# Separate staging buffer and reordered hi/lo split for the last feed-forward operand group of the final tile pair

A Trainium2 kernel in raw Bass, reviewed for correctness before it was run.

## The reference

~~~python
import numpy as np
import jax
import jax.numpy as jnp
def _softmax(x, axis=-1):
    return jax.nn.softmax(x, axis=axis)
def _gelu(x):
    return jax.nn.gelu(x, approximate=True)
def _silu(x):
    return jax.nn.silu(x)
def _sigmoid(x):
    return jax.nn.sigmoid(x)
def _layernorm(x, axis=-1, eps=1e-05):
    m = jnp.mean(x, axis=axis, keepdims=True)
    v = jnp.var(x, axis=axis, keepdims=True)
    return (x - m) / jnp.sqrt(v + eps)
def _scatter_add(tgt, idx, src, axis=0):
    return tgt.at[idx].add(src)
def _segment_sum(src, seg, n):
    return jax.ops.segment_sum(src, seg, n)
kernel_name = 'mk_flamingo_gated_d1_seqx_r2_0164e8'
def setup_inputs(seed: int=0):
    np.random.seed(seed)
    _w = jnp.asarray
    def _rec_inputs():
        import jax
        import jax.numpy as jnp
        _rk = jax.random.key(seed)
        x = -0.0003929 + 0.9999 * jax.random.normal(jax.random.fold_in(_rk, 1), (4, 2048, 512), jnp.float32)
        _lenS = 2048 - jax.random.randint(jax.random.fold_in(_rk, 7), (4,), 0, max(1, 2048 // 4) + 1, jnp.int32)
        _lenS2 = 77 - jax.random.randint(jax.random.fold_in(_rk, 8), (4,), 0, max(1, 77 // 4) + 1, jnp.int32)
        _ctx_768P = jax.random.normal(jax.random.fold_in(_rk, 11), (4, 16, 384), jnp.float32)
        _ctx_768c = jax.random.dirichlet(jax.random.fold_in(_rk, 511), 0.3 * jnp.ones((16,), jnp.float32), (4, 77))
        _ctx_768t = jnp.einsum('bsk,bkd->bsd', _ctx_768c, _ctx_768P)
        _ctx_768t = _ctx_768t * jax.lax.rsqrt(jnp.mean(jnp.square(_ctx_768t)) + 1e-12) * 0.953939
        ctx_768 = 2.09791e-05 + 1.00001 * (_ctx_768t + 0.3 * jax.random.normal(jax.random.fold_in(_rk, 611), (4, 77, 384), jnp.float32))
        _g = jax.random.normal(jax.random.fold_in(_rk, 9001), (2, 1), jnp.float32)
        _g = jnp.sign(_g) * jnp.maximum(jnp.abs(_g), 1.0) + (_g == 0) * 1.0
        g_xattn = _g[0]
        g_ffn = _g[1]
        return (x, ctx_768, g_xattn, g_ffn)
    x, ctx_768, g_xattn, g_ffn = _rec_inputs()
    def _L0_xattn_setup():
        import jax, jax.numpy as jnp
        import numpy as np
        HEADS = 16
        DIM_HEAD = 64
        SCALE = DIM_HEAD ** (-0.5)
        key = jax.random.key(seed)
        ks = jax.random.split(key, 7)
        B, SQ, SKV, QD, CD, ID = (4, 2048, 512, 512, 384, HEADS * DIM_HEAD)
        s = lambda d: 1.0 / np.sqrt(d)
        return {'x': jax.random.normal(ks[0], (B, SQ, QD), jnp.float32), 'context': jax.random.normal(ks[1], (B, SKV, CD), jnp.float32), 'Wq': jax.random.normal(ks[2], (QD, ID), jnp.float32) * s(QD), 'Wk': jax.random.normal(ks[3], (CD, ID), jnp.float32) * s(CD), 'Wv': jax.random.normal(ks[4], (CD, ID), jnp.float32) * s(CD), 'Wo': jax.random.normal(ks[5], (ID, QD), jnp.float32) * s(ID), 'bo': jnp.zeros((QD,), jnp.float32)}
    _L0_xattn_all = _L0_xattn_setup()
    _L0_xattn_in = {k: v for k, v in _L0_xattn_all.items() if k in ('Wq', 'Wk', 'Wv', 'Wo', 'bo')}
    del _L0_xattn_all
    def _L0_ffn_setup():
        import jax, jax.numpy as jnp
        import numpy as np
        NUM_OPS, B, T, D = (8, 8, 256, 512)
        key = jax.random.key(seed)
        k1, k2, k3, k4 = jax.random.split(key, 4)
        x = jax.random.normal(k1, (B, T, D), dtype=jnp.float32)
        W = jax.random.normal(k2, (NUM_OPS, D, D), dtype=jnp.float32) * 0.02
        b = jnp.zeros((NUM_OPS, D), dtype=jnp.float32)
        logits = 0.001 * jax.random.normal(k3, (NUM_OPS,), dtype=jnp.float32)
        u = jax.random.uniform(k4, (NUM_OPS,), dtype=jnp.float32, minval=1e-06, maxval=1.0 - 1e-06)
        return {'x': x, 'W': W, 'b': b, 'logits': logits, 'u': u}
    _L0_ffn_all = _L0_ffn_setup()
    _L0_ffn_in = {k: v for k, v in _L0_ffn_all.items() if k in ('W', 'b', 'logits', 'u')}
    del _L0_ffn_all
    return {'x': x, 'ctx_768': ctx_768, 'g_xattn': g_xattn, 'g_ffn': g_ffn, 'L0_xattn_Wq': _L0_xattn_in['Wq'], 'L0_xattn_Wk': _L0_xattn_in['Wk'], 'L0_xattn_Wv': _L0_xattn_in['Wv'], 'L0_xattn_Wo': _L0_xattn_in['Wo'], 'L0_xattn_bo': _L0_xattn_in['bo'], 'L0_ffn_W': _L0_ffn_in['W'], 'L0_ffn_b': _L0_ffn_in['b'], 'L0_ffn_logits': _L0_ffn_in['logits'], 'L0_ffn_u': _L0_ffn_in['u']}
def reference(x, ctx_768, g_xattn, g_ffn, L0_xattn_Wq, L0_xattn_Wk, L0_xattn_Wv, L0_xattn_Wo, L0_xattn_bo, L0_ffn_W, L0_ffn_b, L0_ffn_logits, L0_ffn_u):
    import jax
    import jax.numpy as jnp
    def _L0_xattn_ref(x, context, Wq, Wk, Wv, Wo, bo):
        import jax, jax.numpy as jnp
        import numpy as np
        HEADS = 16
        DIM_HEAD = 64
        SCALE = DIM_HEAD ** (-0.5)
        b, sq, _ = x.shape
        def split_heads(t):
            return t.reshape(b, -1, HEADS, DIM_HEAD).transpose(0, 2, 1, 3)
        q = split_heads(x @ Wq)
        k = split_heads(context @ Wk)
        v = split_heads(context @ Wv)
        sim = jnp.einsum('bhid,bhjd->bhij', q, k) * SCALE
        attn = jax.nn.softmax(sim, axis=-1)
        out = jnp.einsum('bhij,bhjd->bhid', attn, v)
        out = out.transpose(0, 2, 1, 3).reshape(b, sq, HEADS * DIM_HEAD)
        return out @ Wo + bo
    def _L0_ffn_ref(x, W, b, logits, u):
        import jax, jax.numpy as jnp
        import numpy as np
        NUM_OPS, B, T, D = (8, 8, 256, 512)
        gumbel = -jnp.log(-jnp.log(u))
        idx = jnp.argmax(jax.nn.log_softmax(logits) + gumbel)
        out = jnp.einsum('btd,de->bte', x, W[idx]) + b[idx]
        return out
    x = x + jnp.tanh(g_xattn[0]) * _L0_xattn_ref(_layernorm(x, axis=-1), ctx_768, L0_xattn_Wq, L0_xattn_Wk, L0_xattn_Wv, L0_xattn_Wo, L0_xattn_bo)
    x = x + jnp.tanh(g_ffn[0]) * _L0_ffn_ref(_layernorm(x, axis=-1), L0_ffn_W, L0_ffn_b, L0_ffn_logits, L0_ffn_u)
    return x
_drawn_inputs = setup_inputs
def setup_inputs(seed=0):
    import zlib
    import numpy as np
    out = dict(_drawn_inputs(seed))
    spreads = {'L0_xattn_bo': (0.0, 0.1), 'L0_ffn_b': (0.0, 0.1)}
    factors = {}
    for name, (base, spread) in spreads.items():
        noise = np.random.default_rng([zlib.crc32(name.encode()), seed]).standard_normal(out[name].shape)
        drawn = base * np.exp(spread * noise) if base else spread * noise
        out[name] = jnp.asarray(drawn.astype(out[name].dtype))
    for name, factor in factors.items():
        out[name] = (out[name] * factor).astype(out[name].dtype)
    return out
~~~

## The kernel before

This version passed the check below.

Parts that the change does not touch are left out, as marked.

~~~python
from contextlib import ExitStack
import concourse.bass as bass
from concourse import mybir
ALU = mybir.AluOpType
ACT = mybir.ActivationFunctionType
AX = mybir.AxisListType
F32 = mybir.dt.float32
F16 = mybir.dt.float16
U32 = mybir.dt.uint32
P = 128
HEADS = 16
DH = 64
EPS = 1e-5
FOLD_BITS = 7
XN_BITS = 8
PROB_BITS = 14
WF_BITS = 12
FLOOR = 1e-15
def flamingo_layer(nc, x, ctx_in, g_xattn, g_ffn, wq, wk, wv, wo, bo, ffn_w, ffn_b, logits, u, out):
    B, SQ, D = x.shape
    _, J, CD = ctx_in.shape
    ID = HEADS * DH
    HJ = HEADS * J
    NOPS = ffn_w.shape[0]
    KT = D // P
    CT = CD // P
    HP = ID // P
    BJ = B * J
    NQ = SQ // P
    NC = -(-HJ // P)
    PW = 2 * J
    CORE = DH
    REST = J - CORE
    MAIN = HEADS * CORE // P
    BODY = (NC - 1) * P
    TAIL = HJ - BODY
    TH = TAIL // 2
    LOW = NC * P
    KEYS = 2 * NC * P
    SIDE = 4 * P
    FOURS = HP // 2
    assert BODY == (MAIN + 1) * P and TAIL % 2 == 0 and TAIL + TH <= P
    HB = 512 // J
    BANKS = [(h, min(h + HB, HEADS)) for h in range(0, HEADS, HB)]
    NT = B * NQ
    RING = 2 * B
    FIRST = 6
    LOOPS = (NT - 2 - FIRST) // RING
    HD = D // 2
    PAIRS = NT // 2 - 1
    PRODUCTS = 7
    assert B == 4 and D == 512 and len(BANKS) == 3 and (NT - 2 - FIRST) % RING == 0
    with ExitStack() as stack:
        def sb(name, shape, dt=F32):
            return stack.enter_context(nc.sbuf_tensor(name, shape, dt))
        def sem(name):
            return stack.enter_context(nc.semaphore(name))
        class Carve:
            def __init__(self, base):
                self.base, self.at = base, 0
            def take(self, words):
                self.at += words
                return self.base[:, self.at - words:self.at]
        A_WORDS = B * HJ
# ... lines 65 to 80 left out
        MAIN_WORDS = B * 2 * MAIN * D // 2
# ... lines 82 to 92 left out
        c.at = RING * D
        xT = c.take(D)
        bo_split = xT.bitcast(F16).rearrange("p (s n) -> p s n", s=2)
        xT = xT.bitcast(F16).rearrange("p (s k n) -> p s k n", s=2, k=KT)
        room_b = c.take(D)
        xs = c.take(D).bitcast(F16).rearrange("p (s n) -> p s n", s=2)
        folds = c.at
        probs = c.take(HJ)
        xn_late = at(folds - HD, D)
        ps = c.take(KEYS // 2).bitcast(F16)
        pT = c.take(KEYS // 2).bitcast(F16).rearrange("p (c n) -> p c n", n=P)
        wf_split = c.take(PRODUCTS * D).bitcast(F16).rearrange("p (m s k n) -> p m s k n", m=PRODUCTS, s=2, k=2)
        x2T_at = c.at
        x2T = c.take(PRODUCTS * HD).bitcast(F16)
        x2s = c.take(D).bitcast(F16)
        room_a = c.take(D)
        room_c = c.take(HD)
        bias = c.take(D)
        assert c.at == 16592
        ident = bias[:, 0:P]
        xT_second = xr[:, RING - 1, :].bitcast(F16).rearrange("p (s k n) -> p s k n", s=2, k=KT)
        pT_last = fold_area[:, 0:KEYS // 2].bitcast(F16).rearrange("p (c n) -> p c n", n=P)
        c = Carve(fold_area)
        c.at = A_WORDS
        lone_stage = [c.take(D).bitcast(F16).rearrange("p (s n) -> p s n", s=2) for _ in range(2)]
        lone_turned = [c.take(D).bitcast(F16).rearrange("p (s j k n) -> p s j k n", s=2, j=2, k=2) for _ in range(2)]
        corner_raw = c.take(D).rearrange("p (k n) -> p k n", k=2)
        corner_split = c.take(D).bitcast(F16).rearrange("p (s k n) -> p s k n", s=2, k=2)
        wf_raw = at(x2T_at, KT * D).rearrange("p (k n) -> p k n", k=KT)
        wf_quarter = [[wf_raw[:, 2 * r:2 * r + 2, n * HD:(n + 1) * HD] for n in range(2)] for r in range(2)]
        wf_sum = [room.rearrange("p (k n) -> p k n", k=2) for room in (xr[:, RING - 2, :], xr[:, RING - 1, :], room_b)]
        c = Carve(work)
        c.at = folds
        kT = c.take(HP * BJ).rearrange("p (h n) -> p h n", h=HP)
        wqT = c.take(HP * D).rearrange("p (h n) -> p h n", h=HP)
        k_stage = [c.take(2 * BJ).rearrange("p (e n) -> p e n", e=2),
                   at(D + HP * BJ, 2 * BJ).rearrange("p (e n) -> p e n", e=2)]
        assert c.at <= x2T_at and D + HP * BJ + 2 * BJ <= RING * D
        free = x2T_at + KT * D
        v_stage = [at(start, 2 * D).rearrange("p (e n) -> p e n", e=2) for start in (x2T_at, free)]
        side_stage = [at(start, B * HEADS * REST).rearrange("p (b n) -> p b n", b=B) for start in (x2T_at + 2 * D, free)]
        assert free + 2 * D <= 16592 - D and 2 * D + B * HEADS * REST <= KT * D
        pick_area = sb("pick_area", [P, 88])
        pick, pick_idx = pick_area[0:1, 0:80], pick_area[0:1, 80:88].bitcast(U32)
# ... lines 137 to 139 left out
        VV, WO, KK, WQ, WF = range(5)
        FROM = [0, 6, 11, 16, 19]
        PARTS = [5, 4, 4, 2, 1]
# ... lines 143 to 157 left out
        banks = stack.enter_context(nc.psum_tensor("banks", [P, 8, 512], F32))
        S_BANKS = 4
# ... lines 160 to 198 left out
        o_done, x2_ready, x2_stats, x2_var, ve2_ready, x2_rstd, x2n_ready, x2b_ready = (
            sem("o_done"), sem("x2_ready"), sem("x2_stats"), sem("x2_var"), sem("ve2_ready"), sem("x2_rstd"), sem("x2n_ready"), sem("x2b_ready"))
        x2_summed, x2_hi, x2_lo, x2T_turned = sem("x2_summed"), sem("x2_hi"), sem("x2_lo"), sem("x2T_turned")
        f_done, f_added, out_ready = sem("f_done"), sem("f_added"), sem("out_ready")
        x2_lone_hi, x2_lone_lo, f_lone = sem("x2_lone_hi"), sem("x2_lone_lo"), sem("f_lone")
# ... lines 204 to 208 left out
        def valid(o):
            return not isinstance(o, int) or 0 <= o < NT // RING
        def nth(o, m, per=1):
            return o * (RING * per) + m * per
        def nth_pair(o, m, per=1):
            return o * (RING // 2 * per) + m // 2 * per
        def number(o, m):
            return o * RING + m if isinstance(o, int) else None
        def is_tile(o, m, *n):
            return number(o, m) in n
        def positive(o, m, back):
            return not isinstance(o, int) or o * RING + m - back >= 0
        def paired(o, m):
            return not isinstance(o, int) or 0 <= o * RING + m < 2 * PAIRS
        def rows_of(o, m):
            return m % B, bass.ds((o * 2 + m // B) * P, P)
        GROUPS = 4
        def group_place(g):
            start = 2 * g * 2 * HD
            count = 1 if g == 3 else 2
            return x2T[:, start:start + count * 2 * HD].rearrange("p (s j k n) -> p s j k n", s=2, j=count, k=2)
        def group_stage(g):
            return x2s[:, 0:2 * (HD if g == 3 else D)].rearrange("p (s n) -> p s n", s=2)
        def operand(i):
            g, j = ((0, 0), (0, 1), (2, 0), (1, 0), (3, 0), (1, 1), (2, 1))[i]
            return group_place(g)[:, :, j]
        def lone_bank(n, half):
            return banks[:, 2 * (n - 2 * PAIRS) + half, 0:HD]
        AS_LOADED, AS_SUMMED = (0, 1, 6), (4, 3, 2, 5)
        def xn_place(o, m):
            return room_b if is_tile(o, m, 0, 1) else xn_late
        def xT_place(o, m):
            return xT_second if is_tile(o, m, 1) else xT
        PIECES = [(0, 2), (2, 3)]
        EARLY = BANKS[1][1] * CORE // P
        def turned_early(o, m):
            return is_tile(o, m, 0, NT - 1)
# ... lines 246 to 260 left out
        UNITS = KT * HP
        VALUES = B * FOURS
        ROUND = [0, 4, 6, 2]
        STAGED_VALUES = [3, 6, 9, 12, 14]
        STAGED_KEYS = [3, 7, 11, 15, 19, 23, 25]
        V_PIECES = [(0, 2), (2, 4), (4, 8)]
        V_GROUPS = [(0, 2), (2, 4), (4, 6), (6, 7), (7, 8)]
        PROJECT, REMAINDER, VALUE, SPREAD, TURN, KEY, PASS = range(7)
        VISITS = [(PROJECT, 0), (PROJECT, 1), (PROJECT, 2), (REMAINDER, 0), (VALUE, 0), (PROJECT, 3), (REMAINDER, 1), (VALUE, 1),
# ... lines 270 to 284 left out
        LAST_FOLDED = (1, 2, 3, 0)
# ... lines 286 to 299 left out
        def pair_banks(first):
            return banks[:, first:first + 2, 0:BJ].rearrange("p e (b j) -> p e b j", b=B)
        def pair_of_stage(stage):
            return stage.rearrange("p e (b j) -> p e b j", b=B)
        def pair_of_heads(k, s, h):
# ... lines 305 to 316 left out
        def by_rest(ap):
            return ap.rearrange("p (h n) -> p h n", n=REST)
        def low(lo, value, scale, hi):
            return nc.vector.scalar_tensor_tensor(out=lo, in0=value, scalar=scale, in1=hi, op0=ALU.mult, op1=ALU.subtract)
        @block.sync
        def _(sp):
# ... lines 323 to 325 left out
            sp.dma_start(pick[0:1, 8:8 + NOPS], u.rearrange("(a n) -> a n", a=1)).then_inc(small_loaded, 16)
            sp.dma_start(room_b, bo.rearrange("(a n) -> a n", a=1).to_broadcast([P, D])).then_inc(bo_loaded, 16)
            for n in range(4):
                rows = slice(n * HP // 4, (n + 1) * HP // 4)
# ... lines 330 to 341 left out
                sp.wait_ge(semaphore, count)
                sp.sem_inc(turn_due, 1)
            def turn_x(o1, m1):
                due(x_lo, nth(o1, m1) + 1)
                if positive(o1, m1, 1) and not is_tile(o1, m1, 1):
                    due(s_done, nth(o1, m1, len(BANKS)))
                sp.dma_start_transpose(xT_place(o1, m1).rearrange("p s k n -> p (s k) n"),
                                       xs.rearrange("p s n -> p (s n)")).then_inc(xT_turned, 16)
            def load_x(ol, ml):
                if positive(ol, ml, RING):
                    sp.wait_ge(out_stored[ml], nth(ol, 0, 16) // RING if isinstance(ol, int) else ol * 16)
                if is_tile(ol, ml, RING - 1):
                    sp.wait_ge(xT_turned, 32)
                batch, rows = rows_of(ol, ml)
                sp.dma_start(xr[:, ml, :], x[batch, rows, :]).then_inc(x_loaded[ml], 16)
            def turn_group(g):
                sp.dma_start_transpose(group_place(g).rearrange("p s j k n -> p (s j k) n"),
                                       group_stage(g).rearrange("p s n -> p (s n)")).then_inc(x2T_turned, 16)
            sp.wait_ge(pads_set, 1)
            for t in range(KT):
                sp.wait_ge(side_lo, 4 * (t + 1))
                sp.dma_start_transpose(vw_side[:, t].rearrange("p b c n -> p (b c) n"),
                                       sides[:, t].rearrange("p b n -> p (b n)")).then_inc(side_turned, 16)
            sp.wait_ge(bo_ready, 3)
            sp.wait_ge(side_turned, 16 * KT)
            for b in range(B):
                for s in range(2):
                    sp.dma_start(vw_side[TAIL + TH:TAIL + TH + 1, :, b, 2 * s + 1, :],
                                 bo_split[0:1, s, :].rearrange("p (t n) -> p t n", t=KT)).then_inc(bo_set, 16)
            sp.wait_ge(v_folded, 4 * VALUES)
            sp.dma_start(xr[:, 1, :], x[1, 0:P, :]).then_inc(x_loaded[1], 16)
            sp.wait_ge(bo_set, 16 * 2 * B)
            turn_x(0, 0)
# ... lines 375 to 379 left out
            def step(o, m):
                o1, m1 = tile(o, m, 1)
                if m % 2 == 0:
                    ended = tile(o, m, -6)
                    if valid(ended[0]) and paired(*ended) and not is_tile(o, m, NT):
                        store_pair(*ended)
                    pair = tile(o, m, -4)
                    if valid(pair[0]) and paired(*pair):
                        due(x2_lo, nth_pair(*pair, GROUPS) + 3)
                        if positive(*pair, 2):
                            due(f_done, nth_pair(*pair, PRODUCTS))
                        turn_group(2)
                    for lag in (2, 3):
                        ol, ml = tile(o, m, lag)
                        if valid(ol):
                            load_x(ol, ml)
                    if valid(o1) and not is_tile(o, m, 0):
                        turn_x(o1, m1)
                    if is_tile(o, m, NT):
                        turn_lone(NT - 2)
                    if valid(pair[0]) and paired(*pair):
                        due(x2_lo, nth_pair(*pair, GROUPS) + 4)
                        turn_group(3)
                else:
                    pair = tile(o, m, -3)
                    if valid(pair[0]) and paired(*pair):
                        due(x2_lo, nth_pair(*pair, GROUPS) + 1)
                        if positive(*pair, 2):
                            due(f_done, nth_pair(*pair, PRODUCTS) - PRODUCTS + 2)
                        turn_group(0)
                    if valid(o1):
                        turn_x(o1, m1)
                    if valid(pair[0]) and paired(*pair):
                        due(x2_lo, nth_pair(*pair, GROUPS) + 2)
                        if positive(*pair, 2):
                            due(f_done, nth_pair(*pair, PRODUCTS) - PRODUCTS + 6)
                        turn_group(1)
                if is_tile(o, m, NT - 1):
                    sp.wait_ge(s_done, len(BANKS) * NT)
                    sp.dma_start(corner_raw, ffn_w[bass.ds(op, 1), 0:HD, HD:D].rearrange("o (k p) n -> p (o k) n", p=P)).then_inc(corner_loaded, 16)
                if valid(o):
                    turned = probs_place(o, m)
                    early = turned_early(o, m)
                    if not positive(o, m, 1):
                        sp.wait_ge(pad_zeroed, 2)
                    elif not early:
                        due(o_done, nth(o, m))
                    if is_tile(o, m, 1):
# ... lines 428 to 451 left out
            def turn_lone(n):
                place, stage = lone_turned[n - 2 * PAIRS], lone_stage[n - 2 * PAIRS]
                due(x2_lone_hi, n - 2 * PAIRS + 1)
                sp.dma_start_transpose(place[:, 0].rearrange("p j k n -> p (j k) n"), stage[:, 0, :]).then_inc(x2T_high[n - 2 * PAIRS], 16)
                due(x2_lone_lo, n - 2 * PAIRS + 1)
                sp.dma_start_transpose(place[:, 1].rearrange("p j k n -> p (j k) n"), stage[:, 1, :]).then_inc(x2T_low[n - 2 * PAIRS], 16)
            def store_lone(n):
                o, m = tile(0, 0, n)
# ... lines 460 to 472 left out
        def _(pool):
# ... lines 474 to 493 left out
            def side_split(t):
                value, side = side_stage[t % 2], sides[:, t]
                pool.wait_ge(side_staged, 2 * (t + 1))
                nc.gpsimd.tensor_copy(side[:, :, 0:P + TAIL], value).then_inc(side_hi, 1)
                pool.wait_ge(side_hi, t + 1)
                nc.gpsimd.tensor_tensor(side[:, :, 2 * P:3 * P], value[:, :, 0:P], side[:, :, 0:P], ALU.subtract).then_inc(side_lo, 1)
                for n, at in enumerate((P + TAIL, 3 * P + TAIL)):
                    half = slice(P + n * TH, P + (n + 1) * TH)
                    nc.gpsimd.tensor_tensor(side[:, :, at:at + TH], value[:, :, half], side[:, :, half], ALU.subtract).then_inc(side_lo, 1)
                nc.gpsimd.tensor_copy(side[:, :, 3 * P:3 * P + TAIL], side[:, :, P:P + TAIL]).then_inc(side_lo, 1)
            def value_split(n):
                m = staged_before(n)
                value = v_stage[m % 2]
                pool.wait_ge(v_staged, m + 1)
                nc.gpsimd.tensor_copy(value_chunks(n, 0), value).then_inc(v_stage_hi, 1)
                pool.wait_ge(v_stage_hi, m + 1)
                nc.gpsimd.tensor_tensor(value_chunks(n, 1), value, value_chunks(n, 0), ALU.subtract).then_inc(v_stage_lo, 1)
            def key_split(v):
                k, h = key_unit(v)
                n = key_staged_before(v)
                value = pair_of_stage(k_stage[n % 2])
                pool.wait_ge(k_staged, n + 1)
                nc.gpsimd.tensor_copy(pair_of_heads(k, 0, h), value).then_inc(k_stage_hi, 1)
                pool.wait_ge(k_stage_hi, n + 1)
                nc.gpsimd.tensor_tensor(pair_of_heads(k, 1, h), value, pair_of_heads(k, 0, h), ALU.subtract).then_inc(k_stage_lo, 1)
            for kind, n in VISITS:
                if kind == REMAINDER:
# ... lines 521 to 547 left out
            def step(o, m):
# ... lines 549 to 557 left out
                if valid(o2) and m % 2 == 1 and paired(o2, m2):
                    pair = nth_pair(o2, m2, GROUPS)
                    left, right = slice(0, HD), slice(HD, D)
                    if positive(o2, m2, 2):
                        pool.wait_ge(x2_lo, pair)
                    nc.gpsimd.tensor_tensor(room_c, room_b[:, left], room_b[:, right], ALU.add).then_inc(x2_summed, 1)
                    pool.wait_ge(x2_summed, pair + 1)
                    nc.gpsimd.tensor_tensor(room_b[:, left], room_a[:, left], room_b[:, left], ALU.subtract).then_inc(x2_summed, 1)
                    pool.wait_ge(x2_summed, pair + 2)
                    pool.wait_ge(x2_lo, pair + 1)
                    nc.gpsimd.tensor_tensor(room_a[:, left], room_c, room_a[:, left], ALU.subtract).then_inc(x2_summed, 1)
                    pool.wait_ge(x2_summed, pair + 3)
                    nc.gpsimd.tensor_tensor(room_a[:, right], room_a[:, right], room_a[:, left], ALU.subtract).then_inc(x2_summed, 1)
                if valid(o2):
                    if is_tile(o2, m2, 0):
# ... lines 573 to 582 left out
        def _(act):
# ... lines 584 to 596 left out
            act.wait_ge(pick_step, 5)
            nc.scalar.activation(pick[0:1, 48:56], pick[0:1, 40:48], ACT.Ln, scale=-1.0).then_inc(pick_step, 1)
            act.wait_ge(gates_loaded, 32)
            nc.scalar.activation(gates, gate_in, ACT.Tanh).then_inc(gate_ready, 1)
            def x_normalized(o1, m1):
                act.wait_ge(x_rstd, nth(o1, m1, 2) + 2)
                if not is_tile(o1, m1, 0, 1):
                    act.wait_ge(xT_turned, nth(o1, m1, 16))
                    act.wait_ge(p_lo, nth(o1, m1, 4) - 4)
                nc.scalar.activation(xn_place(o1, m1), xr[:, m1, :], ACT.Identity, bias=nm1, scale=rstd1).then_inc(xn_ready, 1)
            def x_high(o1, m1):
                act.wait_ge(xn_ready, nth(o1, m1) + 1)
                if positive(o1, m1, 1):
                    act.wait_ge(xT_turned, nth(o1, m1, 16))
                nc.scalar.activation(xs[:, 0, :], xn_place(o1, m1), ACT.Copy, scale=2.0 ** XN_BITS).then_inc(x_hi, 1)
            for h0, h1 in V_GROUPS:
                act.wait_ge(v_done, h1)
# ... lines 614 to 620 left out
            act.wait_ge(v_copied, len(V_GROUPS))
            nc.scalar.activation(vT[:, 5:HP, :], vT[:, 5:HP, :], ACT.Copy, scale=scale_v).then_inc(v_scaled_end, 1)
            def side_copied(t):
                act.wait_ge(side_done, 2 * (t + 1))
# ... lines 625 to 628 left out
                for e in range(2):
                    place = side_stage[t % 2].rearrange("p b (i e m) -> p b i e m", i=FOURS, e=2)[:, :, :, e, :]
                    value = banks[:, pair_of(REMAINDER, t) + e, 0:B * HP * REST].rearrange("p (b i m) -> p b i m", b=B, i=FOURS)
                    nc.scalar.copy(place, value).then_inc(side_staged, 1)
            def value_high(n):
                first = pair_of(VALUE, n)
# ... lines 635 to 657 left out
            def copy_q(n):
                first = pair_of(TURN, n)
                act.wait_ge(wqT_done, 2 * n + 2)
                act.wait_ge(scale_q_ready, 1)
                nc.scalar.activation(wqT[:, 2 * n:2 * n + 2, :], banks[:, first:first + 2, :], ACT.Copy, scale=scale_q).then_inc(wqT_copied[n % 2], 1)
            for kind, n in VISITS:
                if kind == PROJECT and n > 0:
# ... lines 665 to 678 left out
            def exponentials(o, m, k):
# ... lines 680 to 684 left out
                for h in range(h0, h1):
                    nc.scalar.activation(probs_of(h, h + 1), s_bank(m, k)[:, (h - h0) * J:(h - h0 + 1) * J], ACT.Exp,
                                         bias=nmx[:, h:h + 1], scale=exp_scale, accum_out=sums[:, h:h + 1]).then_inc(exp_done, 1)
            def probs_high(o, m, n):
                h0, h1 = heads_of(PIECES[n])
                act.wait_ge(p_ready, nth(o, m, 2) + n + 1)
                if not positive(o, m, 1):
                    act.wait_ge(pad_zeroed, 2)
                elif n == 0:
                    act.wait_ge(pT_turned, nth(o, m, 16))
                    if is_tile(o, m, 1):
                        for part_turned in pT_parts:
                            act.wait_ge(part_turned, 16)
                values = by_head(probs_of(h0, h1))
                nc.scalar.activation(by_core(ps[:, h0 * CORE:h1 * CORE]), values[:, :, 0:CORE], ACT.Copy,
                                     scale=2.0 ** PROB_BITS).then_inc(p_hi, 1)
                nc.scalar.activation(by_rest(ps[:, MAIN * P + h0 * REST:MAIN * P + h1 * REST]), values[:, :, CORE:J], ACT.Copy,
                                     scale=2.0 ** PROB_BITS).then_inc(p_hi, 1)
            def group_high(g, value):
                nc.scalar.activation(group_stage(g)[:, 0, :], value, ACT.Copy, scale=2.0 ** XN_BITS).then_inc(x2_hi, 1)
            def group_high_of(o, m, g):
                if positive(o, m, 2) or g > 0:
                    act.wait_ge(x2T_turned, nth_pair(o, m, 16 * GROUPS) + 16 * g)
                if g == 0:
                    act.wait_ge(x2n_ready, nth(o, m) + 1)
                    if is_tile(o, m, 0):
                        act.wait_ge(wf_lo, PRODUCTS)
                    group_high(0, room_a)
                elif g == 1:
                    act.wait_ge(x2n_ready, nth(o, m) + 2)
                    act.wait_ge(x2_summed, nth_pair(o, m, GROUPS) + 2)
                    group_high(1, room_b)
                elif g == 2:
                    act.wait_ge(x2_summed, nth_pair(o, m, GROUPS) + 4)
                    group_high(2, room_a)
                else:
                    group_high(3, room_c)
            def lone_high(n):
                act.wait_ge(x2n_ready, n + 1)
                nc.scalar.activation(lone_stage[n - 2 * PAIRS][:, 0, :], room_b if n % 2 else room_a, ACT.Copy,
                                     scale=2.0 ** XN_BITS).then_inc(x2_lone_hi, 1)
            def corner_high():
                act.wait_ge(corner_loaded, 16)
                nc.scalar.activation(corner_split[:, 0], corner_raw, ACT.Copy, scale=scale_f).then_inc(corner_hi, 1)
            def weights_high(places):
                (b11, b12), (b21, b22) = wf_quarter
                t1, t2, t4 = wf_sum
                act.wait_ge(scale_f_ready, 1)
                act.wait_ge(wf_again, 16)
                for i in places:
                    if i == 4:
                        act.wait_ge(wf_summed, 4)
                    part = (b11, b21, t2, b12, t1, t4, b22)[i]
                    nc.scalar.activation(wf_split[:, i, 0], part, ACT.Copy, scale=scale_f).then_inc(wf_hi, 1)
            def step(o, m):
                o1, m1 = tile(o, m, 1)
# ... lines 741 to 744 left out
                if valid(o1):
                    x_normalized(o1, m1)
                    x_high(o1, m1)
                if grouped:
                    group_high_of(*pair, 2 if m % 2 == 0 else 0)
                if valid(o):
                    exponentials(o, m, 0)
                    exponentials(o, m, 1)
                if is_tile(o, m, 2):
                    act.wait_ge(bias_loaded, 16)
                    act.wait_ge(gate_ready, 1)
                    nc.scalar.activation(bias, bias, ACT.Copy, scale=gates[:, 1:2]).then_inc(bias_ready, 1)
                if grouped:
                    if is_tile(o, m, NT):
                        corner_high()
                        lone_high(NT - 2)
                    group_high_of(*pair, 3 if m % 2 == 0 else 1)
                if valid(o):
                    exponentials(o, m, 2)
                    probs_high(o, m, 0)
                    probs_high(o, m, 1)
                    act.wait_ge(p_hi, nth(o, m, 4) + 4)
                    nc.scalar.copy(ps.rearrange("p (s n) -> p s n", s=2)[:, :, HJ:HJ + TH],
                                   ps[:, BODY:HJ].rearrange("p (s n) -> p s n", s=2)).then_inc(p_tail, 1)
                if is_tile(o, m, 0):
                    weights_high(AS_LOADED)
                if is_tile(o, m, 1):
                    weights_high(AS_SUMMED)
            steps(act, step)
        @block.vector
        def _(dve):
            draw_logits, shifted_logits = pick[0:1, 0:8], pick[0:1, 16:24]
# ... lines 777 to 806 left out
            def x_low(o1, m1):
                dve.wait_ge(x_hi, nth(o1, m1) + 1)
                low(xs[:, 1, :], xn_place(o1, m1), 2.0 ** XN_BITS, xs[:, 0, :]).then_inc(x_lo, 1)
            def value_part(n):
                dve.wait_ge(v_copied, n + 1)
# ... lines 812 to 820 left out
            dve.wait_ge(bo_loaded, 16)
            nc.vector.tensor_reduce(bo_scale, room_b, AX.X, ALU.max, apply_absolute_value=True).then_inc(bo_parts, 1)
            dve.wait_ge(bo_parts, 1)
            nc.vector.tensor_scalar(bo_scale, bo_scale, FLOOR, None, ALU.max).then_inc(bo_parts, 1)
# ... lines 825 to 883 left out
            key_part(1)
            nc.vector.tensor_scalar(room_b, room_b, scale_v, None, ALU.mult).then_inc(bo_ready, 1)
            dve.wait_ge(bo_ready, 1)
            nc.vector.tensor_copy(bo_split[0:1, 0, :], room_b[0:1, :]).then_inc(bo_ready, 1)
            dve.wait_ge(bo_ready, 2)
            nc.vector.tensor_tensor(bo_split[0:1, 1, :], room_b[0:1, :], bo_split[0:1, 0, :], ALU.subtract).then_inc(bo_ready, 1)
            for kind, n in VISITS:
                if kind == VALUE:
# ... lines 892 to 927 left out
            NB = len(BANKS)
# ... lines 929 to 941 left out
            def probs_low(o, m, n):
# ... lines 943 to 946 left out
                cols = slice(h0 * CORE, h1 * CORE)
                low(by_core(lo[:, cols]), values[:, :, 0:CORE], 2.0 ** PROB_BITS, by_core(hi[:, cols])).then_inc(p_lo, 1)
                cols = slice(MAIN * P + h0 * REST, MAIN * P + h1 * REST)
                low(by_rest(lo[:, cols]), values[:, :, CORE:J], 2.0 ** PROB_BITS, by_rest(hi[:, cols])).then_inc(p_lo, 1)
            def attention_sum(o, m):
                dve.wait_ge(o_done, nth(o, m) + 1)
                if not positive(o, m, 1):
                    dve.wait_ge(o_scale_ready, 2)
                nc.vector.scalar_tensor_tensor(out=xr[:, m, :], in0=o_ps, scalar=o_scale, in1=xr[:, m, :],
                                               op0=ALU.mult, op1=ALU.add).then_inc(x2_ready, 1)
                dve.wait_ge(x2_ready, nth(o, m) + 1)
                nc.vector.bn_stats(bn2, xr[:, m, :]).then_inc(x2_stats, 1)
            def x2_variance(o, m):
                nc.vector.bn_aggr(mv2, bn2).then_inc(x2_var, 1)
            def x2_normalized(o, m):
                dve.wait_ge(x2_rstd, nth(o, m) + 1)
                if m % 2 == 1 and not positive(o, m, 2):
                    dve.wait_ge(wf_lo, PRODUCTS)
                elif positive(o, m, 2):
                    dve.wait_ge(x2_lo, nth_pair(o, m, GROUPS) - (1 if m % 2 == 0 else 2))
                nc.vector.tensor_scalar(room_b if m % 2 else room_a, xr[:, m, :], mv2[:, 0:1], rstd2, ALU.subtract, ALU.mult).then_inc(x2n_ready, 1)
            def group_low(g, value):
                low(group_stage(g)[:, 1, :], value, 2.0 ** XN_BITS, group_stage(g)[:, 0, :]).then_inc(x2_lo, 1)
            def group_low_of(o, m, g):
                dve.wait_ge(x2_hi, nth_pair(o, m, GROUPS) + g + 1)
                group_low(g, (room_a, room_b, room_a, room_c)[g])
            def lone_low(n):
                dve.wait_ge(x2_lone_hi, n - 2 * PAIRS + 1)
                low(lone_stage[n - 2 * PAIRS][:, 1, :], room_b if n % 2 else room_a, 2.0 ** XN_BITS,
                    lone_stage[n - 2 * PAIRS][:, 0, :]).then_inc(x2_lone_lo, 1)
            def corner_low():
                dve.wait_ge(corner_hi, 1)
                nc.vector.scalar_tensor_tensor(out=corner_split[:, 1], in0=corner_raw, scalar=scale_f, in1=corner_split[:, 0],
                                               op0=ALU.mult, op1=ALU.subtract).then_inc(corner_lo, 1)
            def added(o, m, i):
                part = (chain, side_sum, chain, cross, chain, cross, chain)[i]
                ends = is_tile(o, m, NT - 4)
                done = ((3, 1, 4, 2, 5, 6, 7) if ends else (1, 2, 3, 4, 5, 6, 7))[i]
                tile_half = (0, 0, 1, 1, 1, 1, 0)[i]
                cols = (slice(0, HD), slice(0, HD), slice(0, HD), slice(HD, D), slice(HD, D), slice(0, HD), slice(HD, D))[i]
                half = xr[:, m + tile_half, cols]
                dve.wait_ge(f_done, nth_pair(o, m, PRODUCTS) + done)
                if i == 0:
                    dve.wait_ge(x2b_ready, nth(o, m) + 2)
                    if not positive(o, m, 2):
                        dve.wait_ge(f_scale_ready, 1)
                if i in (1, 5):
# ... lines 994 to 997 left out
            def lone_output(n, half):
                o, m = tile(0, 0, n)
                cols = slice(half * HD, (half + 1) * HD)
                dve.wait_ge(f_lone, 2 * (n - 2 * PAIRS) + half + 1)
                dve.wait_ge(x2b_ready, n + 1)
# ... lines 1003 to 1006 left out
                t1, t2, t4 = wf_sum
                for n, i in enumerate(places):
                    part = (b11, b21, t2, b12, t1, t4, b22)[i]
                    dve.wait_ge(wf_hi, highs + n + 1)
                    nc.vector.scalar_tensor_tensor(out=wf_split[:, i, 1], in0=part, scalar=scale_f, in1=wf_split[:, i, 0],
                                                   op0=ALU.mult, op1=ALU.subtract).then_inc(wf_lo, 1)
            def last_steps():
                pair, left, last = tile(0, 0, NT - 4), tile(0, 0, NT - 2), tile(0, 0, NT - 1)
                added(*tile(0, 0, NT - 6), 6)
                dve.wait_ge(x2_stats, NT - 1)
                x2_variance(*left)
                group_low_of(*pair, 2)
                x2_normalized(*left)
                corner_low()
                lone_low(NT - 2)
                for i in (0, 1, 3):
                    added(*pair, i)
                group_low_of(*pair, 3)
                attention_sum(*last)
                dve.wait_ge(x2_stats, NT)
                x2_variance(*last)
                added(*pair, 2)
                x2_normalized(*last)
                lone_low(NT - 1)
                added(*pair, 4)
                lone_output(NT - 2, 0)
                lone_output(NT - 2, 1)
                added(*pair, 5)
                added(*pair, 6)
                lone_output(NT - 1, 0)
                lone_output(NT - 1, 1)
            def step(o, m):
                if is_tile(o, m, NT):
# ... lines 1040 to 1101 left out
        def _(pe):
            def split_products(ps, lhs, rhs, first, last, onto=False):
                for n, (l, r) in enumerate(((0, 0), (0, 1), (1, 0))):
                    mm = nc.tensor.matmul(ps, lhs(l), rhs(r), start=first and n == 0, stop=last and n == 2, skip_group_check=onto)
# ... lines 1106 to 1294 left out
            def product(o, m, i):
# ... lines 1296 to 1299 left out
                if ends and i in (1, 3):
                    pe.wait_ge(f_added, pair - PRODUCTS + 6)
                    pe.wait_ge(x2T_turned, nth_pair(o, m, 16 * GROUPS) + (16 if i == 1 else 32))
                if i == 0:
                    if not positive(o, m, 2):
                        pe.wait_ge(wf_lo, PRODUCTS)
                    else:
                        pe.wait_ge(f_added, pair)
                    pe.wait_ge(x2T_turned, nth_pair(o, m, 16 * GROUPS) + 16)
                if i == 2:
                    pe.wait_ge(x2T_turned, nth_pair(o, m, 16 * GROUPS) + 48)
                if i == 4:
                    pe.wait_ge(x2T_turned, nth_pair(o, m, 16 * GROUPS) + 64)
                if i in (2, 4, 5, 6):
                    pe.wait_ge(f_added, pair + {2: 1, 4: 4 if ends else 3, 5: 4, 6: 5}[i])
# ... lines 1315 to 1367 left out
_INS = ["x", "ctx_768", "g_xattn", "g_ffn", "L0_xattn_Wq", "L0_xattn_Wk", "L0_xattn_Wv", "L0_xattn_Wo", "L0_xattn_bo",
        "L0_ffn_W", "L0_ffn_b", "L0_ffn_logits", "L0_ffn_u"]
def kernel(**inputs):
# ... lines 1371 to 1376 left out
    for name in _INS:
        a = np.ascontiguousarray(inputs[name])
        arrays[f"in_{name}"] = a
        args.append(nc.dram_tensor(f"in_{name}", a.shape, mb.dt.from_np(a.dtype), kind="ExternalInput").ap())
    shape = inputs["x"].shape
    args.append(nc.dram_tensor("out_0", shape, mb.dt.float32, kind="ExternalOutput").ap())
# ... lines 1383 to 1386 left out
~~~

## The change

The tail of the kernel is bound by a chain: group 3 of the last pair must wait until group 2's transpose has drained the shared stage `x2s`. The change gives that one group its own 256-word stage, `last_group`, carved from the fold area, which is dead once the last scores are done. The scalar engine can then write the high half without waiting for group 2's transpose. Group 3's high and low halves also move earlier, the high half ahead of the lone tile's and the low half ahead of the pair's first additions, so its transpose can be issued sooner.

~~~diff
--- before.py
+++ after.py
@@ -117,8 +117,9 @@
         lone_stage = [c.take(D).bitcast(F16).rearrange("p (s n) -> p s n", s=2) for _ in range(2)]
         lone_turned = [c.take(D).bitcast(F16).rearrange("p (s j k n) -> p s j k n", s=2, j=2, k=2) for _ in range(2)]
         corner_raw = c.take(D).rearrange("p (k n) -> p k n", k=2)
         corner_split = c.take(D).bitcast(F16).rearrange("p (s k n) -> p s k n", s=2, k=2)
+        last_group = c.take(HD).bitcast(F16).rearrange("p (s n) -> p s n", s=2)
         wf_raw = at(x2T_at, KT * D).rearrange("p (k n) -> p k n", k=KT)
         wf_quarter = [[wf_raw[:, 2 * r:2 * r + 2, n * HD:(n + 1) * HD] for n in range(2)] for r in range(2)]
         wf_sum = [room.rearrange("p (k n) -> p k n", k=2) for room in (xr[:, RING - 2, :], xr[:, RING - 1, :], room_b)]
         c = Carve(work)
@@ -226,9 +227,11 @@
         def group_place(g):
             start = 2 * g * 2 * HD
             count = 1 if g == 3 else 2
             return x2T[:, start:start + count * 2 * HD].rearrange("p (s j k n) -> p s j k n", s=2, j=count, k=2)
-        def group_stage(g):
+        def group_stage(g, last=False):
+            if last:
+                return last_group
             return x2s[:, 0:2 * (HD if g == 3 else D)].rearrange("p (s n) -> p s n", s=2)
         def operand(i):
             g, j = ((0, 0), (0, 1), (2, 0), (1, 0), (3, 0), (1, 1), (2, 1))[i]
             return group_place(g)[:, :, j]
@@ -353,11 +356,11 @@
                 if is_tile(ol, ml, RING - 1):
                     sp.wait_ge(xT_turned, 32)
                 batch, rows = rows_of(ol, ml)
                 sp.dma_start(xr[:, ml, :], x[batch, rows, :]).then_inc(x_loaded[ml], 16)
-            def turn_group(g):
+            def turn_group(g, last=False):
                 sp.dma_start_transpose(group_place(g).rearrange("p s j k n -> p (s j k) n"),
-                                       group_stage(g).rearrange("p s n -> p (s n)")).then_inc(x2T_turned, 16)
+                                       group_stage(g, last).rearrange("p s n -> p (s n)")).then_inc(x2T_turned, 16)
             sp.wait_ge(pads_set, 1)
             for t in range(KT):
                 sp.wait_ge(side_lo, 4 * (t + 1))
                 sp.dma_start_transpose(vw_side[:, t].rearrange("p b c n -> p (b c) n"),
@@ -398,9 +401,9 @@
                     if is_tile(o, m, NT):
                         turn_lone(NT - 2)
                     if valid(pair[0]) and paired(*pair):
                         due(x2_lo, nth_pair(*pair, GROUPS) + 4)
-                        turn_group(3)
+                        turn_group(3, is_tile(o, m, NT))
                 else:
                     pair = tile(o, m, -3)
                     if valid(pair[0]) and paired(*pair):
                         due(x2_lo, nth_pair(*pair, GROUPS) + 1)
@@ -699,12 +702,13 @@
                 nc.scalar.activation(by_core(ps[:, h0 * CORE:h1 * CORE]), values[:, :, 0:CORE], ACT.Copy,
                                      scale=2.0 ** PROB_BITS).then_inc(p_hi, 1)
                 nc.scalar.activation(by_rest(ps[:, MAIN * P + h0 * REST:MAIN * P + h1 * REST]), values[:, :, CORE:J], ACT.Copy,
                                      scale=2.0 ** PROB_BITS).then_inc(p_hi, 1)
-            def group_high(g, value):
-                nc.scalar.activation(group_stage(g)[:, 0, :], value, ACT.Copy, scale=2.0 ** XN_BITS).then_inc(x2_hi, 1)
+            def group_high(g, value, last=False):
+                nc.scalar.activation(group_stage(g, last)[:, 0, :], value, ACT.Copy, scale=2.0 ** XN_BITS).then_inc(x2_hi, 1)
             def group_high_of(o, m, g):
-                if positive(o, m, 2) or g > 0:
+                last = g == 3 and is_tile(o, m, NT - 4)
+                if (positive(o, m, 2) or g > 0) and not last:
                     act.wait_ge(x2T_turned, nth_pair(o, m, 16 * GROUPS) + 16 * g)
                 if g == 0:
                     act.wait_ge(x2n_ready, nth(o, m) + 1)
                     if is_tile(o, m, 0):
@@ -717,9 +721,9 @@
                 elif g == 2:
                     act.wait_ge(x2_summed, nth_pair(o, m, GROUPS) + 4)
                     group_high(2, room_a)
                 else:
-                    group_high(3, room_c)
+                    group_high(3, room_c, last)
             def lone_high(n):
                 act.wait_ge(x2n_ready, n + 1)
                 nc.scalar.activation(lone_stage[n - 2 * PAIRS][:, 0, :], room_b if n % 2 else room_a, ACT.Copy,
                                      scale=2.0 ** XN_BITS).then_inc(x2_lone_hi, 1)
@@ -756,10 +760,11 @@
                     nc.scalar.activation(bias, bias, ACT.Copy, scale=gates[:, 1:2]).then_inc(bias_ready, 1)
                 if grouped:
                     if is_tile(o, m, NT):
                         corner_high()
+                    group_high_of(*pair, 3 if m % 2 == 0 else 1)
+                    if is_tile(o, m, NT):
                         lone_high(NT - 2)
-                    group_high_of(*pair, 3 if m % 2 == 0 else 1)
                 if valid(o):
                     exponentials(o, m, 2)
                     probs_high(o, m, 0)
                     probs_high(o, m, 1)
@@ -964,13 +969,14 @@
                     dve.wait_ge(wf_lo, PRODUCTS)
                 elif positive(o, m, 2):
                     dve.wait_ge(x2_lo, nth_pair(o, m, GROUPS) - (1 if m % 2 == 0 else 2))
                 nc.vector.tensor_scalar(room_b if m % 2 else room_a, xr[:, m, :], mv2[:, 0:1], rstd2, ALU.subtract, ALU.mult).then_inc(x2n_ready, 1)
-            def group_low(g, value):
-                low(group_stage(g)[:, 1, :], value, 2.0 ** XN_BITS, group_stage(g)[:, 0, :]).then_inc(x2_lo, 1)
+            def group_low(g, value, last=False):
+                stage = group_stage(g, last)
+                low(stage[:, 1, :], value, 2.0 ** XN_BITS, stage[:, 0, :]).then_inc(x2_lo, 1)
             def group_low_of(o, m, g):
                 dve.wait_ge(x2_hi, nth_pair(o, m, GROUPS) + g + 1)
-                group_low(g, (room_a, room_b, room_a, room_c)[g])
+                group_low(g, (room_a, room_b, room_a, room_c)[g], g == 3 and is_tile(o, m, NT - 4))
             def lone_low(n):
                 dve.wait_ge(x2_lone_hi, n - 2 * PAIRS + 1)
                 low(lone_stage[n - 2 * PAIRS][:, 1, :], room_b if n % 2 else room_a, 2.0 ** XN_BITS,
                     lone_stage[n - 2 * PAIRS][:, 0, :]).then_inc(x2_lone_lo, 1)
@@ -1018,11 +1024,11 @@
                 group_low_of(*pair, 2)
                 x2_normalized(*left)
                 corner_low()
                 lone_low(NT - 2)
+                group_low_of(*pair, 3)
                 for i in (0, 1, 3):
                     added(*pair, i)
-                group_low_of(*pair, 3)
                 attention_sum(*last)
                 dve.wait_ge(x2_stats, NT)
                 x2_variance(*last)
                 added(*pair, 2)
~~~

## The check

The check is the build for the chip, then a run in the instruction-level simulator with its race detector on. The run must end, and the outputs must be finite and agree with the reference within bounds. The ways it can end:

A. it passes
B. a data race: two accesses to the same memory (SBUF, PSUM or DRAM) that nothing orders, a PSUM bank conflict among them
C. a semaphore race: a wait that different increments can meet, or an increment or clear that is not ordered with a wait and can change what the wait sees
D. deadlock or hang: instructions wait on each other for ever, whether the build finds the cycle, the simulator stops, or the run times out
E. NaN or inf turns up in an output or on the way
F. wrong values: finite, but they differ from the reference by more than the check allows
G. a read of memory that was never written or still holds another tile's data, or an access out of bounds
H. the build refuses the kernel: no space, an operand or instruction that the hardware rules do not allow, or a check of the builder such as low-precision accumulation
I. the chip stops the program with an error

## The review, before the run

With the shapes given, NT = 64, RING = 8 and PAIRS = 31. The last pair is tiles 60 and 61, and the changed path runs once, at step 64. `is_tile` is False for a symbolic `o`, so the loop trips keep the old code. SP, ACT and DVE all select `last_group` for the same group: `is_tile(o, m, NT)` on SP, and `is_tile(o, m, NT - 4)` on the pair elsewhere.

**Space.** A_WORDS is 4·1232 = 4928. The earlier carves end at 4928 + 6·512 = 8000, and `last_group` takes 8000..8256. The size of `fold_area` is not shown. The carve stays inside a second A_WORDS chunk (up to 9856), so it should fit. The shape is 2×256 fp16, the same as the old group 3 stage.

**Reuse of the fold area.** ACT writes `last_group` after `corner_high`, which waits for `corner_loaded`. That load is issued after `sp.wait_ge(s_done, len(BANKS) * NT)`. All score reads of the folded keys are therefore over.

**Inside `last_group`.** DVE waits for `x2_hi` +4 before the low half. SP waits `due(x2_lo, ... + 4)` before the transpose. Both are ordered.

**`room_c`.** Pool's write is the first `x2_summed` of the pair. ACT has already waited for +2 and +4 in groups 1 and 2. No later pair rewrites it.

**`room_a`.** `x2_normalized(62)` waits for `x2_lo` ≥ 123, so group 2's reads are done before it is overwritten. Group 3 does not read it.

**Deadlock.**
- ACT runs high 2, corner, high 3, lone 62.
- DVE runs low 2, normalize 62, corner, lone 62, low 3.
- Lone 62 on ACT needs only normalize 62 on DVE, and high 3 has no wait, so no cycle appears.
- `x2_hi` and `x2_lo` still rise in group order.

**`x2T_turned`: the least trusted place.** All four group transposes increment it by 16. For the last pair the base is 30·64 = 1920. Group 2 brings it to 1968 and group 3 to 1984. PE waits for an intermediate value before product 2: `pe.wait_ge(x2T_turned, nth_pair(o, m, 16 * GROUPS) + 48)`.

Before the change, ACT waited for `x2T_turned` +48 before group 3's high half. That wait protected `x2s`, and it also kept transpose 3 from being issued until transpose 2 had completed. Only one transpose was ever in flight on this semaphore. The new `and not last` removes that wait.

Other paths could still order transpose 2's completion before transpose 3's issue:
- SP issues `turn_group(2)`, then the two transposes of `turn_lone`, then `turn_group(3, ...)`. It waits for `x2_lone_hi`, `x2_lone_lo` and `x2_lo` only.
- ACT's last wait on `x2T_turned` is +32, in group 2's high half.
- DVE, up to low 3, waits for the earlier pair's `f_done`, `x2_stats`, `x2_rstd`, `x2_lo`, `x2_hi`, `corner_hi` and `x2_lone_hi`. None of these follows transpose 2.
- `added(*pair, ...)` now comes after low 3. Even before, its first three products needed only +16 and +32.

So transposes 2 and 3 can be in flight together. The wait for 1968 needs 16 more than 1952, and that can be a mix, such as 8 from each transpose. PE could then read group 2's operand before it has landed.

The Trainium skill, in DMA: Bandwidth & Descriptors, says completion is not FIFO per issuing engine. It also says two in-flight DMAs sharing a semaphore make such a count ambiguous, so being on the same SP queue does not help. The kernel avoids this elsewhere: `turn_lone` uses separate `x2T_high` and `x2T_low`, and early probability turns use `pT_parts`.

The product 4 wait at +64 is safe, since it needs both transposes. The +48 wait is the one a race detector should reject. A report as a data race on `x2T` is possible. If DMAs on one queue are taken as ordered, the version passes. Values in the simulator would probably be right.

**Numerics.** The same split and scale are used, so the values are unchanged.

A 0.20, B 0.09, C 0.64, D 0.02, E 0.005, F 0.015, G 0.015, H 0.01, I 0.005.

Forecast: C.

## The result

The version failed with a semaphore race.

~~~text
SemaphoreRace: SP (I-697) increments semaphore 240:x2T_turned from 1968 to 1984 and is not ordered after PE (I-5650)'s wait for it >= 1968, which can be met by SP (I-688) (incremented it to 1968) and also by this update: on hardware the wait may pass after either.
~~~

## The repair

A later version passed the same check. Against the failing version:

~~~diff
--- before.py
+++ after.py
@@ -197,18 +197,19 @@
         rsum_ready, p_ready, p_hi, p_lo, pT_turned, pad_zeroed = (
             sem("rsum_ready"), sem("p_ready"), sem("p_hi"), sem("p_lo"), sem("pT_turned"), sem("pad_zeroed"))
         p_tail, pT_parts = sem("p_tail"), [sem(f"pT_part{i}") for i in range(3)]
         o_done, x2_ready, x2_stats, x2_var, ve2_ready, x2_rstd, x2n_ready, x2b_ready = (
             sem("o_done"), sem("x2_ready"), sem("x2_stats"), sem("x2_var"), sem("ve2_ready"), sem("x2_rstd"), sem("x2n_ready"), sem("x2b_ready"))
         x2_summed, x2_hi, x2_lo, x2T_turned = sem("x2_summed"), sem("x2_hi"), sem("x2_lo"), sem("x2T_turned")
         f_done, f_added, out_ready = sem("f_done"), sem("f_added"), sem("out_ready")
         x2_lone_hi, x2_lone_lo, f_lone = sem("x2_lone_hi"), sem("x2_lone_lo"), sem("f_lone")
         x2T_high, x2T_low = ([sem(f"{w}{n}") for n in range(2)] for w in ("x2T_high", "x2T_low"))
+        last_turned = sem("last_turned")
         corner_loaded, corner_hi, corner_lo = sem("corner_loaded"), sem("corner_hi"), sem("corner_lo")
         block = stack.enter_context(nc.Block())
         def tile(o, m, lag):
             return o + (m + lag) // RING, (m + lag) % RING
         def valid(o):
             return not isinstance(o, int) or 0 <= o < NT // RING
         def nth(o, m, per=1):
             return o * (RING * per) + m * per
         def nth_pair(o, m, per=1):
@@ -353,19 +354,19 @@
             def load_x(ol, ml):
                 if positive(ol, ml, RING):
                     sp.wait_ge(out_stored[ml], nth(ol, 0, 16) // RING if isinstance(ol, int) else ol * 16)
                 if is_tile(ol, ml, RING - 1):
                     sp.wait_ge(xT_turned, 32)
                 batch, rows = rows_of(ol, ml)
                 sp.dma_start(xr[:, ml, :], x[batch, rows, :]).then_inc(x_loaded[ml], 16)
             def turn_group(g, last=False):
                 sp.dma_start_transpose(group_place(g).rearrange("p s j k n -> p (s j k) n"),
-                                       group_stage(g, last).rearrange("p s n -> p (s n)")).then_inc(x2T_turned, 16)
+                                       group_stage(g, last).rearrange("p s n -> p (s n)")).then_inc(last_turned if last else x2T_turned, 16)
             sp.wait_ge(pads_set, 1)
             for t in range(KT):
                 sp.wait_ge(side_lo, 4 * (t + 1))
                 sp.dma_start_transpose(vw_side[:, t].rearrange("p b c n -> p (b c) n"),
                                        sides[:, t].rearrange("p b n -> p (b n)")).then_inc(side_turned, 16)
             sp.wait_ge(bo_ready, 3)
             sp.wait_ge(side_turned, 16 * KT)
             for b in range(B):
                 for s in range(2):
@@ -1309,19 +1310,22 @@
                 if i == 0:
                     if not positive(o, m, 2):
                         pe.wait_ge(wf_lo, PRODUCTS)
                     else:
                         pe.wait_ge(f_added, pair)
                     pe.wait_ge(x2T_turned, nth_pair(o, m, 16 * GROUPS) + 16)
                 if i == 2:
                     pe.wait_ge(x2T_turned, nth_pair(o, m, 16 * GROUPS) + 48)
                 if i == 4:
-                    pe.wait_ge(x2T_turned, nth_pair(o, m, 16 * GROUPS) + 64)
+                    if ends:
+                        pe.wait_ge(last_turned, 16)
+                    else:
+                        pe.wait_ge(x2T_turned, nth_pair(o, m, 16 * GROUPS) + 64)
                 if i in (2, 4, 5, 6):
                     pe.wait_ge(f_added, pair + {2: 1, 4: 4 if ends else 3, 5: 4, 6: 5}[i])
                 x2 = operand(i)
                 for k in range(2):
                     mm = split_products(place, lambda s: x2[:, s, k, :], lambda s: wf_split[:, i, s, k, :], start and k == 0, k == 1, i in (2, 4, 5, 6))
                 mm.then_inc(f_done, 1)
             def lone(n):
                 turned = lone_turned[n - 2 * PAIRS]
                 if n == NT - 2:
~~~

## Which parts matter

Each of these was run through the same check:

- only the part of the repair at lines 206 to 206 (from `corner_loaded, corner_hi, corner_lo = sem("corner_loaded"), sem("corne`) of the failing version: failed with a semaphore race, as before
- the repair without its part at lines 362 to 362 (from `group_stage(g, last).rearrange("p s n -> p (s n)")).then_inc(x2T_turne`) of the failing version: failed with a semaphore race, as before
- the repair without its part at lines 1318 to 1318 (from `pe.wait_ge(x2T_turned, nth_pair(o, m, 16 * GROUPS) + 64)`) of the failing version: deadlocked ("DeadlockException: Deadlock detected! / simulate(): machine quiescent with 5 timeline(s) still parked — deadlock: /   core 0 I-3585: parked on SemWait { wait: SyncWait { sync_type: semaphore, id: 241, ant_name: Some("f_done"), wait_mode: sem_ge_imm, wait_value: Some(215), wait_reg: None }, receive_overhead_ns: 11 }")

## Why

**The fault.** `x2T_turned` carries the completion counts of all four group transposes. PE waits on it at intermediate values, and such a wait is sound only if the transposes it counts finish before the next one is issued. The change removed what guaranteed that for the last two transposes of the last pair.

**The values.** The last pair starts at tile 60, so o = 7 and m = 4. `nth_pair(o, m, 16 * GROUPS)` is 7·256 + 2·64 = 1920. Group 2's transpose takes the semaphore to 1968 and group 3's takes it to 1984. These are the figures in the message. The PE wait is the one for product 2, `nth_pair(o, m, 16 * GROUPS) + 48`, which is 1968.

**Before the change.** ACT waited for `x2T_turned` at +48 before group 3's high half. That high half led by `x2_hi` to DVE's low half, and by `x2_lo` to SP's `turn_group(3)`. The wait protected the shared stage `x2s`, and by the same chain it kept transpose 3 from being issued until transpose 2 had completed.

**After the change.** `last_group` removes the need to protect the stage, and `and not last` drops the wait. SP then issues group 2, the two lone transposes and group 3. Its `due` waits between them are on `x2_lone_hi`, `x2_lone_lo` and `x2_lo`. In the printed code none of these follows the completion of transpose 2. Both increments of 16 can therefore be outstanding together, and the wait for 1968 can be met by either.

In the printed code, PE's wait was not ordered before the last increment in the passing version either. What the old version had was an order between the two increments. The checker's exact rule is not shown.

**The repair.** Three parts act together.
- The declaration of `last_turned` changes nothing alone: that run failed with the same race.
- The `then_inc(last_turned if last else x2T_turned, 16)` line removes the race. `x2T_turned` now ends at 1968, so only the transposes of groups 0 to 2 can meet the wait. Without this line the race remained.
- The PE branch `pe.wait_ge(last_turned, 16)` moves product 4 to the new semaphore. Without it the program deadlocked.

That deadlock follows from the counts. In `product`, PE waits for `x2T_turned` before the matmuls whose last one increments `f_done`. With the increment redirected and the wait left at 1984, PE's product 4 can never start. DVE's `added(*pair, 4)` waits for `f_done` at 210 + 5 = 215, the value in the tool text. So DVE waits for PE, and PE waits for an increment that no longer exists. The tool names only the `f_done` wait. PE as the holder is read from the code.

This is a cure, because the waits of products 2 and 4 now each have one set of increments that can meet them. Group 2's data is still covered: `operand` gives it to products 2 and 6, and product 2 comes first (`done` 4 against 7) and still waits for +48. Product 4 reads group 3.

**Not part of the fault.** The repair leaves `last_group`, the earlier high half and the earlier low half in place, and it passed. Putting the ACT wait back while keeping the new stage should also restore the order, at the cost of the overlap; not run.

**Not settled.** No run shows whether the failing version would also have produced wrong values.

## On a chip

It could do harm on a chip. The skill page "DMA: Bandwidth & Descriptors" says that completion is not FIFO per issuing engine and that two in-flight DMAs sharing a semaphore can fill a count between them, so PE's product 2 could read group 2's operand in `x2T` before it has landed. No chip run is shown, and how often the timing would allow it is unknown.

## The review in hindsight

The review forecast C and named the wait and the value that the tool reported. The deciding step was to ask what else the removed ACT wait had done: "That wait protected `x2s`, and it also kept transpose 3 from being issued until transpose 2 had completed." A private stage makes the wait look redundant, and the review did not stop there. It then went through the waits of SP, ACT and DVE, looking for another path from transpose 2's completion to transpose 3's issue, and found none.

One of its hedges, "If DMAs on one queue are taken as ordered, the version passes", is answered by the run: two SP transposes on one semaphore were not taken as ordered. The room for `last_group` was left at "should fit", since the size of `fold_area` is among the left-out lines. The repaired version keeps that carve and passed. There is no real flaw.

## What to carry to other kernels

When a new buffer makes a reuse wait unnecessary, check what else that wait ordered before removing it. In particular, see whether it kept two DMAs that share a semaphore from being in flight together while some engine waits for a value between their increments. If they may now overlap, one way out is to give the later DMA its own semaphore. Every wait for the old total must then be changed to match, since redirecting the increment without moving the wait deadlocked here, and a waiter that also needs the earlier DMA's data must still be ordered after that data has landed. For a wait on a value between the increments of two DMAs that share a semaphore, issue from the same queue is no substitute for waiting on the earlier completion.
